# Layer norm, complex linear recurrence and block-quantised gated MLP added to input

A Trainium2 kernel in raw Bass, and a series of changes to it. Each change is traced through the code, then its result is given.

The kernel works on groups of four 128-row tiles (`TG`) and, for the MLP, on pairs of tiles (`PAIR`). The vector engine computes layer-norm statistics, block scales, the rounding of the hidden values and the scans; the scalar engine normalises, applies Silu and copies PSUM banks to SBUF. GpSimd divides and rescales the x and down-weight blocks, rescales most hidden blocks and multiplies by the phase tables, while the tensor engine transposes and runs the gate, up and down matmuls. PSUM buffers such as `ps_u`, `ps_h` and `ps_o` serve several of these stages in turn, and SBUF buffers rotate over two to four copies. Every engine has its own instruction stream, and counted semaphores alone order work between streams.

## The inputs

The reference program's inputs, by name, type and shape:

~~~text
L0_attn_x: float32 [4, 1024, 128]
L0_attn_phazor_init_re: float32 [128]
L0_attn_phazor_init_im: float32 [128]
L0_attn_phazor_angle: float32 [128]
L0_attn_ln_minus_ln_phazor_abs: float32 [128]
L0_attn_last_conv_re: float32 [128]
L0_attn_last_conv_im: float32 [128]
L0_attn_ln_phazor_scale: float32 [128]
L0_ffn_w_gate: float32 [352, 128]
L0_ffn_w_up: float32 [352, 128]
L0_ffn_w_down: float32 [128, 352]
~~~

## The kernel

This version passes the check below. Parts that the changes do not touch are left out, as marked.

~~~python
import math
import concourse.bass as bass
from concourse import mybir
from contextlib import ExitStack
def build(nc, x_in, params_in, w_in, out):
    F32, BF16, I32 = mybir.dt.float32, mybir.dt.bfloat16, mybir.dt.int32
    ALU = mybir.AluOpType
    ACT = mybir.ActivationFunctionType
    X_AXIS = mybir.AxisListType.X
    B, L, D = x_in.shape
    P = 128
    I = w_in.shape[1] - 6 * P
    NCH = 3
    ROWS = [min(P, I - P * c) for c in range(NCH)]
    CUT = [min(P * c, I - P) for c in range(NCH)]
    TWICE = P * (NCH - 1) - CUT[-1]
    BLK = 16
    TG = 4
    PAIR = 2
    GT = TG * P
    HALVES = L // GT
    NG = B * HALVES
    NT = B * L // P
    NP = NT // PAIR
    XB = D // BLK
    HB = I // BLK
    WB = w_in.shape[1] // BLK
    HBP = PAIR * HB
    XBG = TG * XB
    GU = 2 * NCH * P
    FIRST = 3
    TINY = 1e-12
    NUDGE = 1.0 + 2.0 ** -22
    K = 2.0 ** 22
    FLOOR = 1.5 * K
    BEND = 2.0 ** 23 / 12
    BASE = 2.0 ** 24 / 3
    ROUND = 1.5 * 2.0 ** 23
# ... lines 39 to 41 left out
    with ctx:
        def sb(name, shape, dt=F32):
            return ctx.enter_context(nc.sbuf_tensor(name, shape, dt))
        def ps(name, shape):
            return ctx.enter_context(nc.psum_tensor(name, shape, F32))
        def sem(name):
            return ctx.enter_context(nc.semaphore(name))
# ... lines 49 to 60 left out
        consts = sb("consts", [P, 4])
        steps = sb("steps", [P, GT + 1], I32)
        turns = sb("turns", [P, GT + 1])
        whole = sb("whole", [P, GT + 1])
        fold = sb("fold", [P, GT + 1])
        diag = [sb(f"diag{k}", [P, P]) for k in range(3)]
        cos_t = sb("cos_t", [P, GT + 1])
        sin_t = sb("sin_t", [P, GT + 1])
        in_re = sb("in_re", [P, GT])
        in_im = sb("in_im", [P, GT])
        out_re = sb("out_re", [P, GT])
        out_im = sb("out_im", [P, GT])
        turned = sb("turned", [P, B, 4])
        vec = sb("vec", [P, 24])
        expo = sb("expo", [P, 1], I32)
        bn = sb("bn", [P, NT, 6])
        mean = sb("mean", [P, NT])
        var = sb("var", [P, NT])
        rstd = sb("rstd", [P, NT])
        tmp = sb("tmp", [P, NT])
        shift = sb("shift", [P, NT])
        xn = [sb(f"xn{k}", [P, GT]) for k in range(3)]
        xv = [sb(f"xv{k}", [P, GT]) for k in range(3)]
        xsq = sb("xsq", [P, GT])
        xbig = [sb(f"xbig{k}", [P, GT]) for k in range(2)]
        xt = [sb(f"xt{k}", [P, GT]) for k in range(2)]
        xn_T = [sb(f"xn_T{k}", [P, GT]) for k in range(2)]
        xq_T = [sb(f"xq_T{k}", [P, GT]) for k in range(2)]
        u_re = [sb(f"u_re{k}", [P, GT]) for k in range(2)]
        u_im = [sb(f"u_im{k}", [P, GT]) for k in range(2)]
        g_re = [sb(f"g_re{k}", [P, GT]) for k in range(2)]
        g_im = [sb(f"g_im{k}", [P, GT]) for k in range(2)]
        y_re = [sb(f"y_re{k}", [P, GT]) for k in range(3)]
        y_im = [sb(f"y_im{k}", [P, GT]) for k in range(3)]
        den = [sb(f"den{k}", [P, HBP + XBG]) for k in range(4)]
        inv = [sb(f"inv{k}", [P, HBP + XBG]) for k in range(2)]
        den_x = [sb(f"den_x{g}", [P, XBG]) for g in range(FIRST)]
        inv_x = [sb(f"inv_x{g}", [P, XBG]) for g in range(FIRST)]
        wd_v = sb("wd_v", [P, I])
# ... lines 100 to 191 left out
        def blocks(ap):
            return ap.rearrange("p (b e) -> p b e", e=BLK)
        def spread(ap):
            return ap.unsqueeze(2).to_broadcast([ap.shape[0], ap.shape[1], BLK])
        def flat(t):
            return t.rearrange("p j n -> p (j n)")
        def col(n):
            return vec[:, n:n + 1]
        def p(n):
            return par[:, n:n + 1]
        theta, decay, gate, neg_gate = col(2), col(10), col(11), col(12)
        first_re, first_im, neg_turn = col(18), col(19), col(20)
        base_c, quarter_c, round_c, unround_c = (consts[:, n:n + 1] for n in range(4))
        X_COLS = slice(HBP, HBP + XBG)
        def in_tiles(t):
            return t[:, :].rearrange("d (p j) -> d j p", j=TG)
        def slot(q):
            return ps_u[:, q % 2 * PAIR:(q % 2 + 1) * PAIR, :]
        def in_slot(q, j0=0, j1=PAIR):
            return slot(q)[:, j0:j1, 0:I]
        def slot_blocks(q, j0=0, j1=PAIR):
            return in_slot(q, j0, j1).rearrange("p j (b e) -> p j b e", e=BLK)
        def maxima(q):
            return slot(q)[:, 0, I:I + HBP + XBG]
        def decay_row(q):
            return slot(q)[:, 0, 511:512].to_broadcast([P, GT])
        def pair_scales(t, j0=0, j1=PAIR):
            a = t[:, j0 * HB:j1 * HB].rearrange("p (j b) -> p j b", b=HB).unsqueeze(3)
            return a.to_broadcast([P, j1 - j0, HB, BLK])
        def x_scale(g):
            return den_x[g][:, :] if g < FIRST else den[2 * (g - 2) % 4][:, X_COLS]
        def x_inverse(g):
            return inv_x[g][:, :] if g < FIRST else inv[0][:, X_COLS]
        def with_x(q):
            return q % 2 == 0 and FIRST <= q // 2 + 2 < NG
        def hq_blocks(q, j0=0, j1=PAIR):
            return hq[q % 3][:, j0:j1, :].rearrange("p j (b e) -> p j b e", e=BLK)
        def hn_blocks(q, j0=0, j1=PAIR):
            return hn[q % 3][:, j0:j1, :].rearrange("p j (b e) -> p j b e", e=BLK)
        w_v = flat(ps_u[:, :, :])[:, 0:GU]
        LAST = NP - 1
        def parts(q):
            return ((0, PAIR),) if q < LAST else tuple((j, j + 1) for j in range(PAIR))
        def done(q, n=None):
            return q + 1 if q < LAST else LAST + 1 + (PAIR - 1 if n is None else n)
        def x_parts(g):
            return ((0, GT // 2), (GT // 2, GT)) if g == 0 else ((0, GT),)
        def x_done(g, n=1):
            return g + 1 + n
        @block.sync
        def _(sp):
            for g in range(NG):
                if g == HALVES:
                    sp.dma_start(w_raw[:, :], w_in[:, :]).then_inc(s_w, 16)
                sp.dma_start(x_all[:, g * TG:(g + 1) * TG, :], x_tiles[g]).then_inc(s_x[g], 16)
            for g in range(NG - 1):
                sp.wait_ge(s_oc, g + 1)
                sp.dma_start(out_tiles[g], x_all[:, g * TG:(g + 1) * TG, :]).then_inc(s_store, 16)
            for n, (j0, j1) in enumerate(((0, 2), (2, 3), (3, 4))):
                sp.wait_ge(s_oc, NG + n + 1)
                sp.dma_start(out_tiles[NG - 1][:, j0:j1, :],
                             x_all[:, (NG - 1) * TG + j0:(NG - 1) * TG + j1, :]).then_inc(s_store, 16)
            sp.wait_ge(s_store, 16 * (NG + 2))
        @block.gpsimd
        def _(pool):
# ... lines 257 to 264 left out
            pool.wait_ge(s_iota, 1)
            pool.tensor_scalar(turns[:, :], steps[:, :], theta, 0.0, ALU.mult, ALU.add).then_inc(s_turns, 1)
            n_v = [0]
            def v_step(ins):
                n_v[0] += 1
                ins.then_inc(s_vec, 1)
                pool.wait_ge(s_vec, n_v[0])
# ... lines 272 to 292 left out
            def part_turns():
                pool.wait_ge(s_whole, 2)
                pool.wait_ge(s_stats, 1)
                pool.tensor_tensor(turns[:, :], turns[:, :], whole[:, :], ALU.subtract).then_inc(s_frac, 1)
            def first_state():
                pool.wait_ge(s_sin, 1)
                pool.wait_ge(s_cos, 1)
                pool.tensor_tensor(col(14), p(V_LASTI), sin_t[:, 1:2], ALU.mult).then_inc(s_init, 1)
                pool.tensor_tensor(col(15), p(V_LASTI), cos_t[:, 1:2], ALU.mult).then_inc(s_init, 1)
                pool.tensor_tensor(col(16), p(V_LASTR), cos_t[:, 1:2], ALU.mult).then_inc(s_init, 1)
                pool.tensor_tensor(col(17), p(V_LASTR), sin_t[:, 1:2], ALU.mult).then_inc(s_init, 1)
                pool.wait_ge(s_init, 4)
                pool.tensor_tensor(first_re, col(16), col(14), ALU.subtract).then_inc(s_init, 1)
                pool.tensor_tensor(first_im, col(17), col(15), ALU.add).then_inc(s_init, 1)
                pool.tensor_scalar(neg_turn, sin_t[:, GT:GT + 1], -1.0, None, ALU.mult).then_inc(s_init, 1)
            def divide_x(g, n, c0, c1):
                if g < FIRST:
                    pool.wait_ge(s_xrc, 2 * g + 2)
                else:
                    pool.wait_ge(s_rc, 4 * g - 6)
                if g >= 3:
                    pool.wait_ge(s_xqT, x_done(g - 3))
                pool.tensor_tensor(blocks(xv[g % 3][:, c0:c1]), blocks(xn[g % 3][:, c0:c1]),
                                   spread(x_inverse(g)[:, c0 // BLK:c1 // BLK]), ALU.mult).then_inc(s_xv, 1)
            def shift_x(g, n, c0, c1):
                pool.wait_ge(s_xbig, x_done(g, n))
                pool.tensor_tensor(xt[g % 2][:, c0:c1], xbig[g % 2][:, c0:c1], xv[g % 3][:, c0:c1],
                                   ALU.subtract).then_inc(s_xt, 1)
            def shift_back_x(g, n, c0, c1):
                pool.wait_ge(s_xt, x_done(g, n))
                pool.tensor_tensor(xt[g % 2][:, c0:c1], xbig[g % 2][:, c0:c1], xt[g % 2][:, c0:c1],
                                   ALU.subtract).then_inc(s_xr, 1)
            def scale_x(g, n, c0, c1):
                pool.wait_ge(s_xr, x_done(g, n))
                pool.tensor_tensor(blocks(xv[g % 3][:, c0:c1]), blocks(xt[g % 2][:, c0:c1]),
                                   spread(x_scale(g)[:, c0 // BLK:c1 // BLK]), ALU.mult).then_inc(s_xq, 1)
            def divide_down():
                pool.wait_ge(s_winv, 1)
                pool.tensor_tensor(blocks(wd_v[:, :]), blocks(w_raw[:, GU:]), spread(w_inv[:, GU // BLK:]),
                                   ALU.mult).then_inc(s_dv, 1)
            def round_down():
                pool.wait_ge(s_dbig, 1)
                pool.tensor_tensor(wd_v[:, :], wd_big[:, :], wd_v[:, :], ALU.subtract).then_inc(s_dt, 1)
                pool.wait_ge(s_dt, 1)
                pool.tensor_tensor(wd_v[:, :], wd_big[:, :], wd_v[:, :], ALU.subtract).then_inc(s_dr, 1)
                pool.wait_ge(s_dr, 1)
                pool.tensor_tensor(blocks(w_q[:, GU:]), blocks(wd_v[:, :]), spread(w_scale[:, GU // BLK:]),
                                   ALU.mult).then_inc(s_dq, 1)
            def demodulate(g, table, u, ready, scanned, n_table):
                pool.wait_ge(s_xnTc, g + 1)
                if g == 0:
                    pool.wait_ge(s_intab, n_table)
                if g >= 2:
                    pool.wait_ge(scanned, g - 1)
                pool.tensor_tensor(u[g % 2][:, :], xn_T[g % 2][:, :], table[:, :],
                                   ALU.mult).then_inc(ready, 1)
            def demodulate_re(g):
                demodulate(g, in_re, u_re, s_ure, s_gre, 1)
            def demodulate_im(g):
                demodulate(g, in_im, u_im, s_uim, s_gim, 2)
            def modulate(g, table, state, scanned, y, ready, n_table):
                pool.wait_ge(scanned, g + 1)
                if g == 0:
                    pool.wait_ge(s_outtab, n_table)
                if g >= 3:
                    pool.wait_ge(s_down, TG * (g - 2))
                pool.tensor_tensor(y[g % 3][:, :], state[g % 2][:, :], table[:, :],
                                   ALU.mult).then_inc(ready, 1)
            def modulate_re(g):
                modulate(g, out_re, g_re, s_gre, y_re, s_yre, 1)
            def modulate_im(g):
                modulate(g, out_im, g_im, s_gim, y_im, s_yim, 2)
            def scale_h(q):
                pool.wait_ge(s_hn, done(q))
                if q >= 3:
                    pool.wait_ge(s_hT, PAIR * (q - 2))
                pool.tensor_tensor(hq_blocks(q), hn_blocks(q), pair_scales(den[q % 4]),
                                   ALU.mult).then_inc(s_hq, 1)
# ... lines 371 to 386 left out
            for q in range(NP):
# ... lines 388 to 402 left out
                else:
# ... lines 404 to 417 left out
                    if 0 < g < NG - 1:
                        demodulate_re(g + 1)
            pool.wait_ge(s_hn, done(LAST, 0))
            pool.wait_ge(s_hT, PAIR * (LAST - 2))
            pool.tensor_tensor(hq_blocks(LAST, 0, 1), hn_blocks(LAST, 0, 1), pair_scales(den[LAST % 4], 0, 1),
                               ALU.mult).then_inc(s_hq, 1)
        @block.scalar
        def _(act):
# ... lines 426 to 429 left out
            TURN = 2 * math.pi * (1 - 2.0 ** -22)
            def whole_turns():
                act.wait_ge(s_const, 4)
                act.wait_ge(s_turns, 1)
                act.activation(whole[:, :], turns[:, :], ACT.Identity, bias=round_c).then_inc(s_whole, 1)
                act.wait_ge(s_whole, 1)
                act.activation(whole[:, :], whole[:, :], ACT.Identity, bias=unround_c).then_inc(s_whole, 1)
            def sine_and_cosine():
                act.wait_ge(s_frac, 1)
                act.activation(sin_t[:, :], turns[:, :], ACT.Sin, scale=TURN).then_inc(s_sin, 1)
                act.activation(fold[:, :], turns[:, :], ACT.Abs).then_inc(s_fold, 1)
                act.wait_ge(s_fold, 1)
                act.activation(cos_t[:, :], fold[:, :], ACT.Sin, bias=quarter_c, scale=-TURN).then_inc(s_cos, 1)
            def diagonals():
                act.wait_ge(s_ident, 1)
                act.mul(diag[0][:, :], ident[:, :], p(V_CR)).then_inc(s_diag, 1)
                act.mul(diag[1][:, :], ident[:, :], p(V_CI)).then_inc(s_diag, 1)
                act.wait_ge(s_diag, 1)
                act.mul(diag[2][:, :], diag[0][:, :], -1.0).then_inc(s_diag, 1)
            def copy_in_table(n):
                act.wait_ge(s_tab, n + 1)
                act.copy((in_re, in_im)[n][:, :], ps_o[:, :]).then_inc(s_intab, 1)
            def out_tables():
                act.wait_ge(s_decay, 1)
                act.wait_ge(s_sin, 1)
                act.wait_ge(s_cos, 1)
                act.mul(out_re[:, :], cos_t[:, 0:GT], gate).then_inc(s_outtab, 1)
                act.mul(out_im[:, :], sin_t[:, 0:GT], neg_gate).then_inc(s_outtab, 1)
# ... lines 458 to 461 left out
                act.wait_ge(s_gre, g + 1)
                act.wait_ge(s_gim, g + 1)
                if b == 0:
                    act.wait_ge(s_init, 7)
                act.mul(turned[:, b, 2:3], im, neg_turn).then_inc(s_part, 1)
                act.mul(turned[:, b, 3:4], im, cos_c).then_inc(s_part, 1)
                act.wait_ge(s_part, 2 * b + 1)
                act.activation(turned[:, b, 0:1], re, ACT.Identity, scale=cos_c,
                               bias=turned[:, b, 2:3]).then_inc(s_turned, 1)
                act.wait_ge(s_part, 2 * b + 2)
                act.activation(turned[:, b, 1:2], re, ACT.Identity, scale=sin_c,
                               bias=turned[:, b, 3:4]).then_inc(s_turned, 1)
            def decay_columns():
                act.wait_ge(s_decay, 1)
                act.wait_ge(s_wq, 1)
                for q in range(2):
                    act.copy(slot(q)[:, 0, 511:512], decay).then_inc(s_dcol, 1)
            def abs_w():
                act.wait_ge(s_wv, 1)
                act.activation(w_big[:, :], w_v, ACT.Abs, scale=K).then_inc(s_wabs, 1)
            def copy_weight(n):
                src, dst = ((ps_u[:, 3, :], wg_T[:, :]), (ps_h, wu_T[:, :]), (ps_o, flat(wd_T[:, :, :])))[n]
                act.wait_ge(s_wT, n + 1)
                act.copy(dst, src[:, 0:dst.shape[1]]).then_inc(s_wTc, 1)
            def big_down():
                act.wait_ge(s_dv, 1)
                act.activation(wd_sq[:, :], wd_v[:, :], ACT.Square, scale=math.sqrt(BEND)).then_inc(s_dsq, 1)
                act.wait_ge(s_dsq, 1)
                act.activation(wd_big[:, :], wd_sq[:, :], ACT.Identity, bias=base_c).then_inc(s_dbig, 1)
            def normalise(g, j0, j1):
                if g >= 3 and j0 == 0:
                    act.wait_ge(s_xv, x_done(g - 3))
                    act.wait_ge(s_xnT, g - 2)
                    act.wait_ge(s_xam, g - 2)
                for j in range(j0, j1):
                    t = g * TG + j
                    act.activation(xn[g % 3][:, j * D:(j + 1) * D], x_all[:, t, :], ACT.Identity,
                                   scale=rstd[:, t:t + 1], bias=shift[:, t:t + 1]).then_inc(s_xn, 1)
            def big_x(g, n, c0, c1):
                act.wait_ge(s_xv, x_done(g, n))
                if g >= 1:
                    act.wait_ge(s_xbig, x_done(g - 1))
                act.activation(xsq[:, c0:c1], xv[g % 3][:, c0:c1], ACT.Square,
                               scale=math.sqrt(BEND)).then_inc(s_xsq, 1)
                act.wait_ge(s_xsq, x_done(g, n))
                if g >= 2:
                    act.wait_ge(s_xr, x_done(g - 2))
                act.activation(xbig[g % 2][:, c0:c1], xsq[:, c0:c1], ACT.Identity, bias=base_c).then_inc(s_xbig, 1)
            def copy_xnT(g):
                act.wait_ge(s_xnT, g + 1)
                if g >= 2:
                    act.wait_ge(s_ure, g - 1)
                    act.wait_ge(s_uim, g - 1)
                act.copy(in_tiles(xn_T[g % 2]), ps_x[:, :].rearrange("d (j p) -> d j p", j=TG)).then_inc(s_xnTc, 1)
            def copy_xqT(g, n, c0, c1):
                act.wait_ge(s_xqT, x_done(g, n))
                if g >= 2:
                    act.wait_ge(s_up, TG * (g - 1))
                act.copy(xq_T[g % 2][:, c0:c1], ps_x[:, c0:c1]).then_inc(s_xqTc, 1)
            def silu_tile(t):
                q, j = t // PAIR, t % PAIR
                act.wait_ge(s_gate, t + 1)
                if q >= 2 and j == 0:
                    act.wait_ge(s_h, q - 1)
                act.activation(silu[q % 2][:, j, :], ps_g[:, 0:I], ACT.Silu).then_inc(s_silu, 1)
            def copy_hT(t):
                act.wait_ge(s_hT, t + 1)
                if t >= 3:
                    act.wait_ge(s_down, t - 2)
                act.copy(hq_T[t % 3][:, :], ps_h[:, 0:NCH * P]).then_inc(s_hTc, 1)
            def big_h(q, n, j0, j1):
                act.wait_ge(s_hv, done(q, n))
                act.activation(big[q % 2][:, j0:j1, :], in_slot(q, j0, j1), ACT.Abs, scale=K).then_inc(s_big, 1)
            def copy_out(g):
                act.wait_ge(s_down, TG * (g + 1))
                act.copy(flat(x_all[:, g * TG:(g + 1) * TG, :]), ps_o[:, :]).then_inc(s_oc, 1)
            whole_turns()
            diagonals()
            act.wait_ge(s_stats, 1)
            normalise(0, 0, TG)
            sine_and_cosine()
            normalise(1, 0, PAIR)
            abs_w()
            for n, (c0, c1) in enumerate(x_parts(0)):
                big_x(0, n, c0, c1)
            normalise(1, PAIR, TG)
            copy_in_table(0)
            copy_weight(0)
            copy_xqT(0, 0, 0, GT // 2)
            copy_weight(1)
            decay_columns()
            silu_tile(0)
            silu_tile(1)
            copy_xqT(0, 1, GT // 2, GT)
            big_x(1, 1, 0, GT)
            silu_tile(2)
            copy_in_table(1)
            silu_tile(3)
            copy_xnT(0)
            big_h(0, 0, 0, PAIR)
            big_down()
            copy_xqT(1, 1, 0, GT)
            out_tables()
            act.wait_ge(s_stats, 2)
            normalise(2, 0, TG)
            for q in range(1, NP):
                g = q // 2
                if q % 2 == 0:
                    if g >= 2:
                        copy_out(g - 2)
                    silu_tile(2 * q + 2)
                    if q >= 2:
                        copy_hT(2 * q - 4)
                    silu_tile(2 * q + 3)
                    if q >= 2:
                        copy_hT(2 * q - 3)
                    if g % HALVES:
                        turn_state(g - 1)
                    if g + 1 < NG:
                        copy_xqT(g + 1, 1, 0, GT)
                    if g + 3 < NG:
                        normalise(g + 3, 0, PAIR)
                else:
                    if q < LAST:
                        silu_tile(2 * q + 2)
                    if q >= 2:
                        copy_hT(2 * q - 4)
                    if q > 1 and g + 2 < NG:
                        big_x(g + 2, 1, 0, GT)
                    if q < LAST:
                        silu_tile(2 * q + 3)
                    if q >= 2:
                        copy_hT(2 * q - 3)
                    if g + 1 < NG:
                        copy_xnT(g + 1)
                    if g + 3 < NG:
                        if q == 1:
                            normalise(3, 0, PAIR)
                        normalise(g + 3, PAIR, TG)
                    if q == LAST:
                        copy_out(NG - 2)
                        copy_hT(NT - 4)
                for n, (j0, j1) in enumerate(parts(q)):
                    big_h(q, n, j0, j1)
                if q == 1:
                    big_x(2, 1, 0, GT)
                    copy_weight(2)
            copy_hT(NT - 3)
            copy_hT(NT - 2)
            for t, bank in ((NT - 4, ps_o), (NT - 3, slot(LAST - 1)[:, 0, :])):
                act.wait_ge(s_down, t + 1)
                act.copy(x_all[:, t, :], bank[:, 0:D]).then_inc(s_oc, 1)
            copy_hT(NT - 1)
            for t, bank in ((NT - 2, ps_x), (NT - 1, ps_g)):
                act.wait_ge(s_down, t + 1)
                act.copy(x_all[:, t, :], bank[:, 0:D]).then_inc(s_oc, 1)
        @block.tensor
        def _(pe):
            pe.wait_ge(s_ident, 1)
            def warm(bank, n):
                for _n in range(n):
                    pe.transpose(bank[:, 0:P], ident[:, :], ident[:, :])
            def turn_weight(n):
                if n < 2:
                    pe.wait_ge(s_wq, 1)
                else:
                    pe.wait_ge(s_dq, 1)
                    pe.wait_ge(s_intab, 2)
                for c in range(NCH):
                    if n < 2:
                        dst = (ps_u[:, 3, :], ps_h)[n]
                        w = w_q[0:ROWS[c], (n * NCH + c) * D:(n * NCH + c + 1) * D]
                        m = pe.transpose(dst[:, c * P:c * P + ROWS[c]], w, ident[0:ROWS[c], 0:ROWS[c]])
                    else:
                        w = w_q[:, 2 * NCH * D + CUT[c]:2 * NCH * D + CUT[c] + P]
                        m = pe.transpose(ps_o[:, c * P:(c + 1) * P], w, ident[:, :])
                m.then_inc(s_wT, 1)
            def turn_xn(g):
                pe.wait_ge(s_xn, TG * (g + 1))
                pe.wait_ge(s_xqTc, x_done(g))
                for j in range(TG):
                    m = pe.transpose(ps_x[:, j * P:(j + 1) * P], xn[g % 3][:, j * D:(j + 1) * D], ident[:, :])
                m.then_inc(s_xnT, 1)
            def turn_xq(g, n, c0, c1):
                pe.wait_ge(s_xq, x_done(g, n))
                if g > 0:
                    pe.wait_ge(s_xnTc, g)
                for c in range(c0, c1, P):
                    m = pe.transpose(ps_x[:, c:c + P], xv[g % 3][:, c:c + P], ident[:, :])
                m.then_inc(s_xqT, 1)
            def x_cols(t):
                return xq_T[t // TG % 2][:, t % TG * P:(t % TG + 1) * P]
            def gate_tile(t):
                if t == 0:
                    pe.wait_ge(s_wTc, 1)
                    pe.wait_ge(s_xqTc, 1)
                elif t == PAIR:
                    pe.wait_ge(s_xqTc, 2)
                elif t % TG == 0:
                    pe.wait_ge(s_xqTc, x_done(t // TG))
                if t > 0:
                    pe.wait_ge(s_silu, t)
                pe.matmul(ps_g[:, 0:I], x_cols(t), wg_T[:, :], start=True, stop=True).then_inc(s_gate, 1)
            def up_tile(t):
                q, j = t // PAIR, t % PAIR
                if t == 0:
                    pe.wait_ge(s_wTc, 2)
                    pe.wait_ge(s_dcol, 2)
                if q >= 2 and j == 0:
                    pe.wait_ge(s_hn, done(q - 2))
                pe.matmul(slot(q)[:, j, 0:I], x_cols(t), wu_T[:, :], start=True, stop=True).then_inc(s_up, 1)
            def up_pair(q):
                for j in range(PAIR):
                    up_tile(q * PAIR + j)
            def in_table(n):
                (d0, d1) = ((diag[0], diag[1]), (diag[1], diag[2]))[n]
                if n == 0:
                    pe.wait_ge(s_diag, 3)
                    pe.wait_ge(s_sin, 1)
                    pe.wait_ge(s_cos, 1)
                else:
                    pe.wait_ge(s_intab, 1)
                pe.matmul(ps_o[:, :], d0[:, :], cos_t[:, 0:GT], start=True, stop=False)
                pe.matmul(ps_o[:, :], d1[:, :], sin_t[:, 0:GT], start=False, stop=True).then_inc(s_tab, 1)
            def turn_h(t):
                q, j = t // PAIR, t % PAIR
                if t == NT - 1:
                    pe.wait_ge(s_hqe, 1)
                elif j == 0:
                    pe.wait_ge(s_hq, q + 1)
                if t > 0:
                    pe.wait_ge(s_hTc, t)
                for c in range(NCH):
                    m = pe.transpose(ps_h[:, c * P:(c + 1) * P], hq[q % 3][:, j, CUT[c]:CUT[c] + P], ident[:, :])
                m.then_inc(s_hT, 1)
            def sum_parts(t, o):
                g, j = t // TG, t % TG
                if j == 0:
                    pe.wait_ge(s_yre, g + 1)
                    pe.wait_ge(s_yim, g + 1)
                    if t > 0:
                        pe.wait_ge(s_oc, g)
                pe.matmul(o, ident[:, :], x_all[:, t, :], start=True, stop=False)
                pe.matmul(o, in_tiles(y_re[g % 3])[:, j, :], ident[:, :], start=False, stop=False,
                          is_transpose=True)
                pe.matmul(o, in_tiles(y_im[g % 3])[:, j, :], ident[:, :], start=False, stop=False,
                          is_transpose=True)
            def sum_down(t, o):
                pe.wait_ge(s_hTc, t + 1)
                if t == 0:
                    pe.wait_ge(s_wcut, 1)
                for c in range(NCH):
                    m = pe.matmul(o, hq_T[t % 3][:, c * P:(c + 1) * P], wd_T[:, c, :],
                                  start=False, stop=(c == NCH - 1))
                m.then_inc(s_down, 1)
            def out_cols(t):
                return ps_o[:, t % TG * P:(t % TG + 1) * P]
# ... lines 719 to 722 left out
            turn_weight(1)
            gate_tile(0)
            up_tile(0)
            gate_tile(1)
            turn_xq(0, 1, GT // 2, GT)
            up_tile(1)
            gate_tile(2)
            in_table(1)
            turn_xn(0)
            for q in range(NP):
                a, b = 2 * q - 4, 2 * q - 3
                if q < LAST:
                    gate_tile(2 * q + 3)
                if q >= 2:
                    turn_h(b)
                if q >= 4 and q % 2 == 0 and q // 2 + 1 < NG:
                    turn_xq(q // 2 + 1, 1, 0, GT)
                if q < LAST:
                    up_pair(q + 1)
                if q in (0, 2):
                    turn_xq(q // 2 + 1, 1, 0, GT)
                if q >= 2:
                    sum_parts(a, out_cols(a))
                    sum_down(a, out_cols(a))
                    sum_parts(b, out_cols(b))
                    sum_down(b, out_cols(b))
                if q % 2 == 0 and q // 2 + 1 < NG:
                    turn_xn(q // 2 + 1)
                if q + 1 < LAST:
                    gate_tile(2 * q + 4)
                if q >= 1:
                    turn_h(2 * q - 2)
                if q == 1:
                    turn_weight(2)
            a, b = NT - 4, NT - 3
            ends = (ps_x[:, 0:D], ps_g[:, 0:D])
            aside = slot(LAST - 1)[:, 0, 0:D]
            sum_parts(a, out_cols(a))
            turn_h(b)
            pe.wait_ge(s_hn, LAST)
            sum_parts(b, aside)
            sum_down(a, out_cols(a))
            pe.wait_ge(s_xnTc, NG)
            pe.wait_ge(s_silu, NT)
            for n in range(PAIR):
                sum_parts(NT - 2 + n, ends[n])
            turn_h(NT - 2)
            sum_down(b, aside)
            turn_h(NT - 1)
            for n in range(PAIR):
                sum_down(NT - 2 + n, ends[n])
        @block.vector
        def _(dve):
            dve.wait_ge(s_par, 16)
            dve.tensor_tensor(col(1), p(V_ANG), p(V_SC), ALU.mult).then_inc(s_theta, 1)
            dve.wait_ge(s_theta, 1)
            dve.tensor_scalar(theta, col(1), 1.0 / (2 * math.pi), None, ALU.mult).then_inc(s_theta, 1)
            n_ln = [0]
            def ln_step(ins):
                n_ln[0] += 1
                ins.then_inc(s_ln, 1)
                dve.wait_ge(s_ln, n_ln[0])
            def moments(g0, g1):
                for g in range(g0, g1):
                    dve.wait_ge(s_x[g], 16)
                    for t in range(g * TG, (g + 1) * TG):
                        m = dve.bn_stats(bn[:, t, :], x_all[:, t, :])
                m.then_inc(s_bn, 1)
            def statistics(g0, g1, n):
                ts = slice(g0 * TG, g1 * TG)
                dve.wait_ge(s_bn, n)
                n0 = n_ln[0]
                dve.tensor_tensor(tmp[:, ts], bn[:, ts, 1], bn[:, ts, 4], ALU.subtract).then_inc(s_ln, 1)
                dve.tensor_tensor(var[:, ts], bn[:, ts, 2], bn[:, ts, 5], ALU.add).then_inc(s_ln, 1)
                dve.tensor_tensor(mean[:, ts], bn[:, ts, 1], bn[:, ts, 4], ALU.add).then_inc(s_ln, 1)
                dve.wait_ge(s_ln, n0 + 1)
                dve.scalar_tensor_tensor(tmp[:, ts], tmp[:, ts], 0.25, tmp[:, ts], ALU.mult,
                                         ALU.mult).then_inc(s_ln, 1)
                dve.wait_ge(s_ln, n0 + 2)
                dve.tensor_scalar(var[:, ts], var[:, ts], 1.0 / D, 1e-5, ALU.mult, ALU.add).then_inc(s_ln, 1)
                dve.wait_ge(s_ln, n0 + 5)
                n_ln[0] += 5
                ln_step(dve.tensor_tensor(var[:, ts], tmp[:, ts], var[:, ts], ALU.add))
                ln_step(dve.tensor_scalar(rstd[:, ts].bitcast(I32), var[:, ts].bitcast(I32), -0.5,
                                          float(0x5f3759df), ALU.mult, ALU.add))
                for _n in range(3):
                    ln_step(dve.tensor_tensor(tmp[:, ts], rstd[:, ts], rstd[:, ts], ALU.mult))
                    ln_step(dve.scalar_tensor_tensor(tmp[:, ts], tmp[:, ts], -0.5, var[:, ts],
                                                     ALU.mult, ALU.mult))
                    ln_step(dve.scalar_tensor_tensor(rstd[:, ts], tmp[:, ts], 1.5, rstd[:, ts],
                                                     ALU.add, ALU.mult))
                dve.scalar_tensor_tensor(shift[:, ts], mean[:, ts], -0.5, rstd[:, ts], ALU.mult,
                                         ALU.mult).then_inc(s_stats, 1)
            def scale_of_w():
                dve.wait_ge(s_w, 16)
                dve.tensor_reduce(w_amax[:, :], blocks(w_raw[:, :]), X_AXIS, ALU.max,
                                  apply_absolute_value=True).then_inc(s_wstep, 1)
                dve.wait_ge(s_wstep, 1)
                dve.tensor_scalar(w_inv[:, :], w_amax[:, :], NUDGE / 6, TINY, ALU.mult, ALU.max).then_inc(s_wstep, 1)
                dve.tensor_scalar(w_scale[:, :], w_amax[:, :], 1.0 / 6 / NUDGE, TINY / NUDGE, ALU.mult,
                                  ALU.max).then_inc(s_wstep, 1)
                dve.wait_ge(s_wstep, 2)
                dve.reciprocal(w_inv[:, :], w_inv[:, :]).then_inc(s_winv, 1)
            def divide_w():
                dve.wait_ge(s_winv, 1)
                dve.tensor_tensor(blocks(w_v), blocks(w_raw[:, 0:GU]), spread(w_inv[:, 0:GU // BLK]),
                                  ALU.mult).then_inc(s_wv, 1)
            def round_w():
                dve.wait_ge(s_wabs, 1)
                dve.scalar_tensor_tensor(w_v, w_big[:, :], FLOOR, w_v, ALU.max, ALU.subtract).then_inc(s_wstep, 1)
                dve.wait_ge(s_wstep, 4)
                dve.scalar_tensor_tensor(w_v, w_big[:, :], FLOOR, w_v, ALU.max, ALU.subtract).then_inc(s_wstep, 1)
                dve.wait_ge(s_wstep, 5)
                dve.tensor_tensor(blocks(w_q[:, 0:GU]), blocks(w_v), spread(w_scale[:, 0:GU // BLK]),
                                  ALU.mult).then_inc(s_wq, 1)
            def x_amax(g, dst):
                dve.wait_ge(s_xn, TG * (g + 1))
                dve.tensor_reduce(dst, blocks(xn[g % 3][:, :]), X_AXIS, ALU.max,
                                  apply_absolute_value=True).then_inc(s_xam, 1)
            def scale_of_first_x(g):
                x_amax(g, den_x[g][:, :])
                dve.wait_ge(s_xam, g + 1)
                dve.tensor_scalar(den_x[g][:, :], den_x[g][:, :], NUDGE / 6, TINY * NUDGE, ALU.mult,
                                  ALU.max).then_inc(s_xrc, 1)
                dve.wait_ge(s_xrc, 2 * g + 1)
                dve.reciprocal(inv_x[g][:, :], den_x[g][:, :]).then_inc(s_xrc, 1)
            def product(q):
                dve.wait_ge(s_silu, PAIR * (q + 1))
                dve.wait_ge(s_up, PAIR * (q + 1))
                dve.tensor_tensor(in_slot(q), silu[q % 2][:, :, :], in_slot(q), ALU.mult).then_inc(s_h, 1)
            def amax_h(q):
                dve.wait_ge(s_h, q + 1)
                dve.tensor_reduce(maxima(q)[:, 0:HBP].rearrange("p (j b) -> p j b", b=HB), slot_blocks(q),
                                  X_AXIS, ALU.max, apply_absolute_value=True).then_inc(s_ham, 1)
            def scales(q, x):
                n = HBP + (XBG if x else 0)
                dve.wait_ge(s_ham, q + 1)
                if x:
                    g = q // 2 + 2
                    dve.wait_ge(s_xam, g + 1)
                    dve.wait_ge(s_xv, x_done(g - 1))
                    dve.wait_ge(s_xq, x_done(g - 2))
                dve.tensor_scalar(den[q % 4][:, 0:n], maxima(q)[:, 0:n], NUDGE / 6, TINY * NUDGE, ALU.mult,
                                  ALU.max).then_inc(s_rc, 1)
                dve.wait_ge(s_rc, 2 * q + 1)
                dve.reciprocal(inv[q % 2][:, 0:n], den[q % 4][:, 0:n]).then_inc(s_rc, 1)
            def divide_h(q):
                dve.wait_ge(s_rc, 2 * q + 2)
                for j0, j1 in parts(q):
                    dve.tensor_tensor(slot_blocks(q, j0, j1), slot_blocks(q, j0, j1),
                                      pair_scales(inv[q % 2], j0, j1), ALU.mult).then_inc(s_hv, 1)
            def shift_h(q, n, j0, j1):
                dve.wait_ge(s_big, done(q, n))
                dve.scalar_tensor_tensor(in_slot(q, j0, j1), big[q % 2][:, j0:j1, :], FLOOR, in_slot(q, j0, j1),
                                         ALU.max, ALU.subtract).then_inc(s_ht, 1)
            def shift_back_h(q, n, j0, j1):
                dve.wait_ge(s_ht, done(q, n))
                if q >= 3:
                    dve.wait_ge(s_hq, q - 2)
                dve.scalar_tensor_tensor(hn[q % 3][:, j0:j1, :], big[q % 2][:, j0:j1, :], FLOOR, in_slot(q, j0, j1),
                                         ALU.max, ALU.subtract).then_inc(s_hn, 1)
            def scan(g, q, n, state, u, ready, scanned, made, first):
                dve.wait_ge(ready, g + 1)
# ... lines 886 to 894 left out
                dve.tensor_tensor_scan(state[g % 2][:, :], decay_row(q + 1), u[g % 2][:, :], init,
                                       ALU.mult, ALU.add).then_inc(scanned, 1)
            moments(0, 2)
            statistics(0, 2, 1)
# ... lines 899 to 926 left out
            for n, (j0, j1) in enumerate(parts(LAST)):
                shift_back_h(LAST, n, j0, j1)
            dve.wait_ge(s_hn, done(LAST))
            dve.wait_ge(s_hT, PAIR * (LAST - 2))
            dve.tensor_tensor(hq_blocks(LAST, 1, 2), hn_blocks(LAST, 1, 2), pair_scales(den[LAST % 4], 1, 2),
                              ALU.mult).then_inc(s_hqe, 1)
def kernel(L0_attn_x, L0_attn_phazor_init_re, L0_attn_phazor_init_im, L0_attn_phazor_angle,
# ... lines 934 to 943 left out
    def chunks(w):
        rows, d = w.shape
        n = -(-rows // 128)
        padded = np.zeros((n * 128, d), w.dtype)
        padded[:rows] = w
        return padded.reshape(n, 128, d).transpose(1, 0, 2).reshape(128, n * d)
# ... lines 950 to 954 left out
    aps = [nc.dram_tensor(name, a.shape, F32, kind="ExternalInput").ap() for name, a in ins.items()]
    o = nc.dram_tensor("out", x.shape, F32, kind="ExternalOutput").ap()
# ... lines 957 to 960 left out
~~~

## The check

Each version is built for the chip and then run in the instruction-level simulator with its race detector on. The run must end, and the outputs must be finite and agree with the reference within bounds. A version can fail by a data race (a PSUM bank conflict among them), a semaphore race, a deadlock, NaN or inf, wrong values, a read of memory that it has not written, or a refusal by the build. The simulator fills memory that was never written with NaN and refuses most reads of bytes that still belong to an earlier tile.

## Change 1, to the kernel above

~~~diff
--- before.py
+++ after.py
@@ -626,7 +626,7 @@
                     pe.wait_ge(s_wq, 1)
                 else:
                     pe.wait_ge(s_dq, 1)
-                    pe.wait_ge(s_intab, 2)
+                    pe.wait_ge(s_stats, 2)
                 for c in range(NCH):
                     if n < 2:
                         dst = (ps_u[:, 3, :], ps_h)[n]
~~~

The change makes `turn_weight(2)` wait for `s_stats` at 2 instead of `s_intab` at 2 before it writes `ps_o`. Two things are to be checked: whether `copy_in_table(1)` is ordered before the transposes into `ps_o` by the waits that remain, and whether `s_stats` reaches 2 without depending on anything the tensor engine issues after that wait.

`copy_in_table(1)` reads `ps_o` on the scalar engine, ahead of `silu_tile(3)` and of the `silu_tile(4)` and `silu_tile(5)` of round q = 1. `turn_weight(2)` is the last call of round 1 on the tensor engine. Earlier in that round `gate_tile(2 * q + 4)`, which is `gate_tile(6)`, waits for `s_silu` at 6, and the sixth increment belongs to `silu_tile(5)`. The Trainium skill's PSUM page states that the ScalarE queue is strict FIFO and that matmuls start and complete in program order. The copy therefore lies before the sixth increment, and the transposes into `ps_o` lie after it. `s_dq` still guards `w_q`.

`s_stats` rises by 1 with the last instruction of each `statistics` call. The scalar engine executes `act.wait_ge(s_stats, 2)` before `normalise(2, 0, TG)` and before its loop, hence before `silu_tile(5)`. The sixth `s_silu` increment thus exists only once `s_stats` is 2. When the tensor engine has passed `gate_tile(6)`, the new wait of `turn_weight(2)` is already met, so it cannot block or close a circle.

Verdict: it passes the check.

Result: the version passed the check.

## Change 2, on top of change 1

~~~diff
--- before.py
+++ after.py
@@ -74,10 +74,9 @@
         vec = sb("vec", [P, 24])
         expo = sb("expo", [P, 1], I32)
         bn = sb("bn", [P, NT, 6])
-        mean = sb("mean", [P, NT])
-        var = sb("var", [P, NT])
+        apart = sb("apart", [P, NT])
+        within = sb("within", [P, NT])
         rstd = sb("rstd", [P, NT])
-        tmp = sb("tmp", [P, NT])
         shift = sb("shift", [P, NT])
         xn = [sb(f"xn{k}", [P, GT]) for k in range(3)]
         xv = [sb(f"xv{k}", [P, GT]) for k in range(3)]
@@ -213,6 +212,9 @@
             return in_slot(q, j0, j1).rearrange("p j (b e) -> p j b e", e=BLK)
         def maxima(q):
             return slot(q)[:, 0, I:I + HBP + XBG]
+        def sums(n, count):
+            bank = (ps_h, ps_o)[n]
+            return [bank[:, k * count:(k + 1) * count] for k in range(5)]
         def decay_row(q):
             return slot(q)[:, 0, 511:512].to_broadcast([P, GT])
         def pair_scales(t, j0=0, j1=PAIR):
@@ -474,6 +476,7 @@
             def decay_columns():
                 act.wait_ge(s_decay, 1)
                 act.wait_ge(s_wq, 1)
+                act.wait_ge(s_xrc, 4)
                 for q in range(2):
                     act.copy(slot(q)[:, 0, 511:512], decay).then_inc(s_dcol, 1)
             def abs_w():
@@ -562,6 +565,7 @@
             big_down()
             copy_xqT(1, 1, 0, GT)
             out_tables()
+            silu_tile(4)
             act.wait_ge(s_stats, 2)
             normalise(2, 0, TG)
             for q in range(1, NP):
@@ -582,7 +586,7 @@
                     if g + 3 < NG:
                         normalise(g + 3, 0, PAIR)
                 else:
-                    if q < LAST:
+                    if 1 < q < LAST:
                         silu_tile(2 * q + 2)
                     if q >= 2:
                         copy_hT(2 * q - 4)
@@ -748,8 +752,6 @@
                     sum_down(b, out_cols(b))
                 if q % 2 == 0 and q // 2 + 1 < NG:
                     turn_xn(q // 2 + 1)
-                if q + 1 < LAST:
-                    gate_tile(2 * q + 4)
                 if q >= 1:
                     turn_h(2 * q - 2)
                 if q == 1:
@@ -790,28 +792,29 @@
                 m.then_inc(s_bn, 1)
             def statistics(g0, g1, n):
                 ts = slice(g0 * TG, g1 * TG)
+                means, rests, gaps, var, part = sums(min(g0, 1), (g1 - g0) * TG)
                 dve.wait_ge(s_bn, n)
+                if g0 > 0:
+                    dve.wait_ge(s_intab, 2)
                 n0 = n_ln[0]
-                dve.tensor_tensor(tmp[:, ts], bn[:, ts, 1], bn[:, ts, 4], ALU.subtract).then_inc(s_ln, 1)
-                dve.tensor_tensor(var[:, ts], bn[:, ts, 2], bn[:, ts, 5], ALU.add).then_inc(s_ln, 1)
-                dve.tensor_tensor(mean[:, ts], bn[:, ts, 1], bn[:, ts, 4], ALU.add).then_inc(s_ln, 1)
+                dve.tensor_reduce(means, bn[:, ts, 1:5:3], X_AXIS, ALU.add).then_inc(s_ln, 1)
+                dve.tensor_reduce(rests, bn[:, ts, 2:6:3], X_AXIS, ALU.add).then_inc(s_ln, 1)
                 dve.wait_ge(s_ln, n0 + 1)
-                dve.scalar_tensor_tensor(tmp[:, ts], tmp[:, ts], 0.25, tmp[:, ts], ALU.mult,
-                                         ALU.mult).then_inc(s_ln, 1)
+                for dst in (gaps, apart[:, ts]):
+                    dve.scalar_tensor_tensor(dst, means, 0.5, bn[:, ts, 1], ALU.mult, ALU.subtract).then_inc(s_ln, 1)
                 dve.wait_ge(s_ln, n0 + 2)
-                dve.tensor_scalar(var[:, ts], var[:, ts], 1.0 / D, 1e-5, ALU.mult, ALU.add).then_inc(s_ln, 1)
+                dve.tensor_scalar(within[:, ts], rests, 1.0 / D, 1e-5, ALU.mult, ALU.add).then_inc(s_ln, 1)
+                n_ln[0] += 5
                 dve.wait_ge(s_ln, n0 + 5)
-                n_ln[0] += 5
-                ln_step(dve.tensor_tensor(var[:, ts], tmp[:, ts], var[:, ts], ALU.add))
-                ln_step(dve.tensor_scalar(rstd[:, ts].bitcast(I32), var[:, ts].bitcast(I32), -0.5,
-                                          float(0x5f3759df), ALU.mult, ALU.add))
+                ln_step(dve.tensor_tensor(gaps, gaps, apart[:, ts], ALU.mult))
+                ln_step(dve.tensor_tensor(var, gaps, within[:, ts], ALU.add))
+                ln_step(dve.tensor_scalar(rstd[:, ts].bitcast(I32), var.bitcast(I32), -0.5, float(0x5f3759df),
+                                          ALU.mult, ALU.add))
                 for _n in range(3):
-                    ln_step(dve.tensor_tensor(tmp[:, ts], rstd[:, ts], rstd[:, ts], ALU.mult))
-                    ln_step(dve.scalar_tensor_tensor(tmp[:, ts], tmp[:, ts], -0.5, var[:, ts],
-                                                     ALU.mult, ALU.mult))
-                    ln_step(dve.scalar_tensor_tensor(rstd[:, ts], tmp[:, ts], 1.5, rstd[:, ts],
-                                                     ALU.add, ALU.mult))
-                dve.scalar_tensor_tensor(shift[:, ts], mean[:, ts], -0.5, rstd[:, ts], ALU.mult,
+                    ln_step(dve.tensor_tensor(part, var, rstd[:, ts], ALU.mult))
+                    ln_step(dve.scalar_tensor_tensor(part, part, -0.5, rstd[:, ts], ALU.mult, ALU.mult))
+                    ln_step(dve.scalar_tensor_tensor(rstd[:, ts], part, 1.5, rstd[:, ts], ALU.add, ALU.mult))
+                dve.scalar_tensor_tensor(shift[:, ts], means, -0.5, rstd[:, ts], ALU.mult,
                                          ALU.mult).then_inc(s_stats, 1)
             def scale_of_w():
                 dve.wait_ge(s_w, 16)
@@ -840,9 +843,9 @@
                 dve.tensor_reduce(dst, blocks(xn[g % 3][:, :]), X_AXIS, ALU.max,
                                   apply_absolute_value=True).then_inc(s_xam, 1)
             def scale_of_first_x(g):
-                x_amax(g, den_x[g][:, :])
+                x_amax(g, maxima(1)[:, X_COLS])
                 dve.wait_ge(s_xam, g + 1)
-                dve.tensor_scalar(den_x[g][:, :], den_x[g][:, :], NUDGE / 6, TINY * NUDGE, ALU.mult,
+                dve.tensor_scalar(den_x[g][:, :], maxima(1)[:, X_COLS], NUDGE / 6, TINY * NUDGE, ALU.mult,
                                   ALU.max).then_inc(s_xrc, 1)
                 dve.wait_ge(s_xrc, 2 * g + 1)
                 dve.reciprocal(inv_x[g][:, :], den_x[g][:, :]).then_inc(s_xrc, 1)
~~~

The change moves the `statistics` intermediates to `ps_h` and `ps_o` and the first x maxima to `maxima(1)`, calls `silu_tile(4)` earlier, and drops the loop's `gate_tile(2 * q + 4)`. Two things are to be checked: whether every tile that `silu_tile` awaits on `s_gate` still has its `gate_tile`, and whether `ps_h` and `ps_o` are free of other accesses while `statistics` uses them.

The calls that remain are `gate_tile(0)` to `gate_tile(2)` before the loop and `gate_tile(2 * q + 3)` inside it, which gives tiles 3, 5, 7 and so on. Tile 4 has no gate matmul. On the scalar engine `silu_tile(4)` now stands ahead of `act.wait_ge(s_stats, 2)` and waits for `s_gate` at 5. Tiles 0 to 3 raise `s_gate` to 4. The next increment in tensor order is that of `gate_tile(5)`, which waits for `s_silu` at 5. `silu_tile(0)` to `silu_tile(3)` make 4, and the fifth increment would be that of `silu_tile(4)` itself. Each waits for the other, and `normalise(2, 0, TG)` stays queued behind, so `s_xn` remains at 8 while `x_amax` for group 2 awaits 12.

The sums are ordered. In `ps_h`, the first call's last read raises `s_stats` to 1; the scalar engine awaits that before `abs_w`, `round_w` awaits `s_wabs` and raises `s_wq`, and `turn_weight(1)` awaits `s_wq`. In `ps_o`, the second call awaits `s_intab` at 2, and `turn_weight(2)` awaits `s_stats` at 2. The circle at tile 4 leaves the run stuck.

Verdict: it deadlocks.

Result: the version deadlocked.

~~~text
DeadlockException: Deadlock detected!
simulate(): machine quiescent with 34 timeline(s) still parked — deadlock:
  core 0 I-1605: parked on SemWait { wait: SyncWait { sync_type: semaphore, id: 149, ant_name: Some("xn_tiles_ready"), wait_mode: sem_ge_imm, wait_value: Some(12), wait_reg: None }, receive_overhead_ns: 7 }
  core 0 I-1607: parked on DeviceAcquire { device: Engine { engine: DVE, component: WAIT_STAGE }, role: OTHER, parts: DeviceParts { mask: 65535, mode: 0 } }
  core 0 I-1609: parked on DeviceAcquire { device: Engine { engine: DVE, component: WAIT_STAGE }, role: OTHER, parts: DeviceParts { mask: 65535, mode: 0 } }
  core 0 I-1611: parked on DeviceAcquire { device: Engine { engine: DVE, component: WAIT_STAGE }, role: OTHER, parts: DeviceParts { mask: 65535, mode: 0 } }
[cut]
~~~

## Change 3, on top of change 1

This one passes the check and is taken as given; later changes start from it.

~~~diff
--- before.py
+++ after.py
@@ -74,10 +74,9 @@
         vec = sb("vec", [P, 24])
         expo = sb("expo", [P, 1], I32)
         bn = sb("bn", [P, NT, 6])
-        mean = sb("mean", [P, NT])
-        var = sb("var", [P, NT])
+        apart = sb("apart", [P, NT])
+        within = sb("within", [P, NT])
         rstd = sb("rstd", [P, NT])
-        tmp = sb("tmp", [P, NT])
         shift = sb("shift", [P, NT])
         xn = [sb(f"xn{k}", [P, GT]) for k in range(3)]
         xv = [sb(f"xv{k}", [P, GT]) for k in range(3)]
@@ -213,6 +212,9 @@
             return in_slot(q, j0, j1).rearrange("p j (b e) -> p j b e", e=BLK)
         def maxima(q):
             return slot(q)[:, 0, I:I + HBP + XBG]
+        def sums(n, count):
+            bank = (ps_h, ps_o)[n]
+            return [bank[:, k * count:(k + 1) * count] for k in range(5)]
         def decay_row(q):
             return slot(q)[:, 0, 511:512].to_broadcast([P, GT])
         def pair_scales(t, j0=0, j1=PAIR):
@@ -474,6 +476,7 @@
             def decay_columns():
                 act.wait_ge(s_decay, 1)
                 act.wait_ge(s_wq, 1)
+                act.wait_ge(s_xrc, 4)
                 for q in range(2):
                     act.copy(slot(q)[:, 0, 511:512], decay).then_inc(s_dcol, 1)
             def abs_w():
@@ -562,6 +565,7 @@
             big_down()
             copy_xqT(1, 1, 0, GT)
             out_tables()
+            silu_tile(4)
             act.wait_ge(s_stats, 2)
             normalise(2, 0, TG)
             for q in range(1, NP):
@@ -582,7 +586,7 @@
                     if g + 3 < NG:
                         normalise(g + 3, 0, PAIR)
                 else:
-                    if q < LAST:
+                    if 1 < q < LAST:
                         silu_tile(2 * q + 2)
                     if q >= 2:
                         copy_hT(2 * q - 4)
@@ -741,6 +745,8 @@
                     up_pair(q + 1)
                 if q in (0, 2):
                     turn_xq(q // 2 + 1, 1, 0, GT)
+                if q + 1 < LAST:
+                    gate_tile(2 * q + 4)
                 if q >= 2:
                     sum_parts(a, out_cols(a))
                     sum_down(a, out_cols(a))
@@ -748,8 +754,6 @@
                     sum_down(b, out_cols(b))
                 if q % 2 == 0 and q // 2 + 1 < NG:
                     turn_xn(q // 2 + 1)
-                if q + 1 < LAST:
-                    gate_tile(2 * q + 4)
                 if q >= 1:
                     turn_h(2 * q - 2)
                 if q == 1:
@@ -790,28 +794,29 @@
                 m.then_inc(s_bn, 1)
             def statistics(g0, g1, n):
                 ts = slice(g0 * TG, g1 * TG)
+                means, rests, gaps, var, part = sums(min(g0, 1), (g1 - g0) * TG)
                 dve.wait_ge(s_bn, n)
+                if g0 > 0:
+                    dve.wait_ge(s_intab, 2)
                 n0 = n_ln[0]
-                dve.tensor_tensor(tmp[:, ts], bn[:, ts, 1], bn[:, ts, 4], ALU.subtract).then_inc(s_ln, 1)
-                dve.tensor_tensor(var[:, ts], bn[:, ts, 2], bn[:, ts, 5], ALU.add).then_inc(s_ln, 1)
-                dve.tensor_tensor(mean[:, ts], bn[:, ts, 1], bn[:, ts, 4], ALU.add).then_inc(s_ln, 1)
+                dve.tensor_reduce(means, bn[:, ts, 1:5:3], X_AXIS, ALU.add).then_inc(s_ln, 1)
+                dve.tensor_reduce(rests, bn[:, ts, 2:6:3], X_AXIS, ALU.add).then_inc(s_ln, 1)
                 dve.wait_ge(s_ln, n0 + 1)
-                dve.scalar_tensor_tensor(tmp[:, ts], tmp[:, ts], 0.25, tmp[:, ts], ALU.mult,
-                                         ALU.mult).then_inc(s_ln, 1)
+                for dst in (gaps, apart[:, ts]):
+                    dve.scalar_tensor_tensor(dst, means, 0.5, bn[:, ts, 1], ALU.mult, ALU.subtract).then_inc(s_ln, 1)
                 dve.wait_ge(s_ln, n0 + 2)
-                dve.tensor_scalar(var[:, ts], var[:, ts], 1.0 / D, 1e-5, ALU.mult, ALU.add).then_inc(s_ln, 1)
+                dve.tensor_scalar(within[:, ts], rests, 1.0 / D, 1e-5, ALU.mult, ALU.add).then_inc(s_ln, 1)
+                n_ln[0] += 5
                 dve.wait_ge(s_ln, n0 + 5)
-                n_ln[0] += 5
-                ln_step(dve.tensor_tensor(var[:, ts], tmp[:, ts], var[:, ts], ALU.add))
-                ln_step(dve.tensor_scalar(rstd[:, ts].bitcast(I32), var[:, ts].bitcast(I32), -0.5,
-                                          float(0x5f3759df), ALU.mult, ALU.add))
+                ln_step(dve.tensor_tensor(gaps, gaps, apart[:, ts], ALU.mult))
+                ln_step(dve.tensor_tensor(var, gaps, within[:, ts], ALU.add))
+                ln_step(dve.tensor_scalar(rstd[:, ts].bitcast(I32), var.bitcast(I32), -0.5, float(0x5f3759df),
+                                          ALU.mult, ALU.add))
                 for _n in range(3):
-                    ln_step(dve.tensor_tensor(tmp[:, ts], rstd[:, ts], rstd[:, ts], ALU.mult))
-                    ln_step(dve.scalar_tensor_tensor(tmp[:, ts], tmp[:, ts], -0.5, var[:, ts],
-                                                     ALU.mult, ALU.mult))
-                    ln_step(dve.scalar_tensor_tensor(rstd[:, ts], tmp[:, ts], 1.5, rstd[:, ts],
-                                                     ALU.add, ALU.mult))
-                dve.scalar_tensor_tensor(shift[:, ts], mean[:, ts], -0.5, rstd[:, ts], ALU.mult,
+                    ln_step(dve.tensor_tensor(part, var, rstd[:, ts], ALU.mult))
+                    ln_step(dve.scalar_tensor_tensor(part, part, -0.5, rstd[:, ts], ALU.mult, ALU.mult))
+                    ln_step(dve.scalar_tensor_tensor(rstd[:, ts], part, 1.5, rstd[:, ts], ALU.add, ALU.mult))
+                dve.scalar_tensor_tensor(shift[:, ts], means, -0.5, rstd[:, ts], ALU.mult,
                                          ALU.mult).then_inc(s_stats, 1)
             def scale_of_w():
                 dve.wait_ge(s_w, 16)
@@ -840,9 +845,9 @@
                 dve.tensor_reduce(dst, blocks(xn[g % 3][:, :]), X_AXIS, ALU.max,
                                   apply_absolute_value=True).then_inc(s_xam, 1)
             def scale_of_first_x(g):
-                x_amax(g, den_x[g][:, :])
+                x_amax(g, maxima(1)[:, X_COLS])
                 dve.wait_ge(s_xam, g + 1)
-                dve.tensor_scalar(den_x[g][:, :], den_x[g][:, :], NUDGE / 6, TINY * NUDGE, ALU.mult,
+                dve.tensor_scalar(den_x[g][:, :], maxima(1)[:, X_COLS], NUDGE / 6, TINY * NUDGE, ALU.mult,
                                   ALU.max).then_inc(s_xrc, 1)
                 dve.wait_ge(s_xrc, 2 * g + 1)
                 dve.reciprocal(inv_x[g][:, :], den_x[g][:, :]).then_inc(s_xrc, 1)
~~~

## Change 4, on top of change 3

~~~diff
--- before.py
+++ after.py
@@ -630,7 +630,7 @@
                     pe.wait_ge(s_wq, 1)
                 else:
                     pe.wait_ge(s_dq, 1)
-                    pe.wait_ge(s_stats, 2)
+                    pe.wait_ge(s_intab, 2)
                 for c in range(NCH):
                     if n < 2:
                         dst = (ps_u[:, 3, :], ps_h)[n]
~~~

The change makes `turn_weight(2)` wait for `s_intab` at 2 instead of `s_stats` at 2 before it writes `ps_o`. Two things are to be checked: whether the second `statistics` call's last access to its sums in `ps_o` is ordered before those transposes, and whether the chain from `s_stats` through `silu_tile(5)` to `gate_tile(6)` precedes `turn_weight(2)` in tensor-engine order.

The second `statistics` call has `g0 > 0`, so `sums` gives it columns of `ps_o`. Its last access is the read of `means` that writes `shift` and raises `s_stats` to 2. The same call passes `dve.wait_ge(s_intab, 2)` at its top, so `s_intab` is already 2 before its first access there. The new wait in `turn_weight(2)` therefore orders only the table copies, and the order against the sums has to come from the second place.

On the scalar engine `silu_tile(4)` stands before `act.wait_ge(s_stats, 2)`, and `silu_tile(5)` comes after it, in round q = 1. The sixth `s_silu` increment thus exists only after `s_stats` is 2. On the tensor engine round 1 issues `gate_tile(5)`, `up_pair(2)`, then `gate_tile(6)` with its wait for `s_silu` at 6, then `turn_h(0)` and `turn_weight(2)`. The Trainium skill's TensorE page states that matmuls stay in program order and only LDWEIGHTS is pulled ahead, so the transposes follow the last read. `copy_in_table(1)` precedes `silu_tile(3)` on the scalar engine, so the new wait is already met.

Verdict: it passes the check.

Result: the version passed the check.
